# A change to a kernel

A Trainium2 kernel in Tile for eight cores. Each change is traced through the code before it is run; then its result is given, and at the end why.

## The inputs

From the reference program:

~~~python
kernel_name = 'mk_seq_preln_d2_jaxref_r4_504046'
~~~

The reference program's inputs, by name, type and shape, before any split over the cores:

~~~text
L0_attn_y_all: bfloat16 [4, 2048, 256]
L0_attn_Wq: bfloat16 [64, 256]
L0_attn_bq: bfloat16 [64]
L0_attn_Wk: bfloat16 [64, 256]
L0_attn_bk: bfloat16 [64]
L0_attn_Wv: bfloat16 [64, 256]
L0_attn_bv: bfloat16 [64]
L0_attn_Wo: bfloat16 [256, 64]
L0_attn_bo: bfloat16 [256]
L0_ffn_weight: bfloat16 [256, 256]
L0_ffn_bias: bfloat16 [256]
L1_attn_W_Q: bfloat16 [256, 256]
L1_attn_W_K: bfloat16 [256, 256]
L1_attn_W_V: bfloat16 [256, 256]
L1_attn_W_O: bfloat16 [256, 256]
L1_ffn_W_r: bfloat16 [256, 256]
L1_ffn_W_k: bfloat16 [256, 256]
L1_ffn_W_v: bfloat16 [256, 256]
L1_ffn_mu_r: bfloat16 [256]
L1_ffn_mu_k: bfloat16 [256]
~~~

## The kernel

This version passes the check below.

~~~python
import heapq
from contextlib import ExitStack
import ml_dtypes
import numpy as np
from concourse import bass, mybir
from concourse.libnrt import ArmIdentity, get_dma_mask_from_physical
BF = mybir.dt.bfloat16
F32 = mybir.dt.float32
ALU = mybir.AluOpType
AF = mybir.ActivationFunctionType
AX = mybir.AxisListType
TS = [256] * 8
NCH = len(TS)
BASE = [sum(TS[:i]) for i in range(NCH)]
KBS = [(c, o) for c in range(NCH) for o in range(TS[c] // 128)]
FAST = 3
BIG = 76.0
LSTAG = [0, 8000, 8000, 8000, 8000, 8000, 8000, 8000]
FDEF = [4, 5, 5, 6, 6, 6, 7, 7]
def run(streams, tick):
    done, started, heap, seq = {}, {}, [], 0
    pend = dict(streams)
    while pend or heap:
        for nm in list(pend):
            fn, deps, dt = pend[nm]
            if all((d[2:] in started) if d.startswith("s:") else (d in done) for d in deps):
                t0 = max([0] + [started[d[2:]] if d.startswith("s:") else done[d] for d in deps]) + dt
                started[nm] = t0
                heapq.heappush(heap, (t0, seq, nm, fn()))
                seq += 1
                del pend[nm]
        t, _, nm, g = heapq.heappop(heap)
        tick(started, done)
        try:
            dt = next(g)
            heapq.heappush(heap, (t + dt, seq, nm, g))
            seq += 1
        except StopIteration:
            done[nm] = t
def input_shard_spec():
    return {
        "L0_attn_y_all": (("core_a", "core_b"), None, None),
        "L1_attn_W_Q": ("hbm", None),
        "L1_attn_W_K": ("hbm", None),
        "L1_attn_W_V": ("hbm", None),
    }
def _tables():
    bf = ml_dtypes.bfloat16
    t = {}
    p = np.arange(128)
    t["ident"] = np.eye(128, dtype=np.float32).astype(bf)
    for L in sorted(set(TS)):
        o = L // 2
        mk = np.zeros((2, 128, L // 128, o), np.float32)
        mq = np.zeros((2, o // 128, 128, L), np.float32)
        for h in range(2):
            kpos = np.concatenate([h * o + np.arange(o), (1 - h) * o + np.arange(o)])
            qpos = h * o + np.arange(o)
            ok = kpos[:, None] <= qpos[None, :]
            mk[h] = np.where(ok, 0.0, -1e30).reshape(L // 128, 128, o).transpose(1, 0, 2)
            mq[h] = np.where(ok.T, 0.0, -1e30).reshape(o // 128, 128, L)
        t[f"mk{L}"] = mk.astype(bf)
        t[f"mq{L}"] = mq.astype(bf)
    t["negk"] = np.where(p[:, None] <= p[None, :], 0.0, -1e30).astype(bf)
    t["negtri"] = np.tile(np.where(p[None, :] <= p[:, None], 0.0, -1e30), (1, 4)).astype(bf)
    theta = (1.0 / np.float32(10000.0) ** (np.arange(0, 16, 2, dtype=np.float32) / np.float32(16))).astype(np.float32)
    ang = np.outer(np.arange(2048, dtype=np.float32), theta).astype(np.float32)
    ang = np.concatenate([ang, ang], -1)
    co = np.tile(np.cos(ang).astype(np.float32).T, (8, 1)).reshape(128, NCH, 1, TS[0])
    si = np.tile(np.sin(ang).astype(np.float32).T, (8, 1)).reshape(128, NCH, 1, TS[0])
    t["cs"] = np.concatenate([co, si], 2).reshape(128, NCH, 2 * TS[0]).astype(bf)
    sel = np.zeros((128, 68), np.float32)
    hm = np.zeros((128, 4), np.float32)
    for r in range(128):
        hm[r, (r % 64) // 16] = 1
        if r < 64:
            sel[r, 64 + r // 16] = -1 / 8
        else:
            sel[r, (r - 64) // 16] = -1 / 8
    t["sel1"] = sel.astype(bf)
    t["hm"] = hm
    sel0 = np.zeros((65, 65), np.float32)
    sel0[:64, 64] = -1 / 16
    t["sel0"] = sel0.astype(bf)
    oh = np.zeros((128, 8, 512), np.float32)
    for j in range(4):
        oh[64 + j, j, :] = 1
        oh[j, 4 + j, :] = 1
    t["oh"] = oh.astype(bf)
    return t
def kernel(tc, ins, outs):
    nc = tc.nc
    dve, act, pool, pe, sp = nc.vector, nc.scalar, nc.gpsimd, nc.tensor, nc.sync
    EP = mybir.EngineType.Pool
    ES = mybir.EngineType.SP
    out = outs[0]
    a0 = {k[len("L0_attn_"):]: v for k, v in ins.items() if k.startswith("L0_attn_")}
    f0 = {k[len("L0_ffn_"):]: v for k, v in ins.items() if k.startswith("L0_ffn_")}
    a1 = {k[len("L1_attn_"):]: v for k, v in ins.items() if k.startswith("L1_attn_")}
    f1 = {k[len("L1_ffn_"):]: v for k, v in ins.items() if k.startswith("L1_ffn_")}
    tabs = {k: nc.inline_tensor(np.ascontiguousarray(v), name="tab_" + k) for k, v in _tables().items()}
    inv = {}
    for k in range(128):
        a = ArmIdentity(k, n=128)
        inv[a.logical] = a.pa
    with ExitStack() as es:
        cp = es.enter_context(tc.sbuf_pool(name="const", bufs=1))
        wp = es.enter_context(tc.sbuf_pool(name="work", bufs=2))
        w1 = es.enter_context(tc.sbuf_pool(name="work1", bufs=2))
        pw = es.enter_context(tc.sbuf_pool(name="pexp", bufs=6))
        dp = es.enter_context(tc.tile_pool(name="dram", bufs=1, space=bass.MemoryType.DRAM))
        psA = es.enter_context(tc.psum_pool(name="psA", bufs=1))
        PS, held = {}, [0]
        PSN = [(2, 3, 2), (1, 2, 4), (1, 0, 3)]
        def phase(k):
            if "es" in PS:
                PS.pop("es").close()
            PS["k"] = k
            if k is None:
                return
            PS["es"] = e2 = ExitStack()
            for nm, n in zip("PLS", PSN[k]):
                if n:
                    PS[nm] = e2.enter_context(tc.psum_pool(name=f"ps{nm}", bufs=n, reuse_waits="tile"))
        phase(0)
        def after(m, o):
            tc.add_manual_dep(m.ins, o.ins.name, mybir.DependencyInfo(mybir.DependencyClass.NoSync, mybir.DependencyReason.DATA), reason="order")
        first = {}
        def ct(shape, dt, name):
            return cp.tile(shape, dt, name=name)
        def psum(stream):
            def mm():
                return PS[stream].tile([128, 512], F32, name="mm" + stream, tag="mm")
            def mmb():
                return PS[stream].tile([128, 1024], BF, name="mmb" + stream, tag="mm")
            return mm, mmb
        def scratch(stream, nf, nb_):
            pf = es.enter_context(tc.sbuf_pool(name="f" + stream, bufs=nf))
            pb = es.enter_context(tc.sbuf_pool(name="b" + stream, bufs=nb_))
            def tf(n, name):
                return pf.tile([128, 512], F32, name=name + stream, tag="f")[:, 0:n]
            def tb(n, name):
                return pb.tile([128, 512], BF, name=name + stream, tag="b")[:, 0:n]
            return tf, tb
        mmL, mmbL = psum("L")
        mmP, mmbP = psum("P")
        tfL, tbL = scratch("L", 4, 6)
        tfP, tbP = scratch("P", 1, 10)
        tfF, tbF = scratch("F", 2, 4)
        h_sp = sp.partition_id() % 2
        y = a0["y_all"]
        xin = [ct([128, TS[c] // 128, 256], BF, f"xin{c}") for c in range(NCH)]
        def load_x(c):
            o = TS[c] // 2
            nb = o // 128
            sp.dma_start(out=xin[c][:, 0:nb, :],
                         in_=y[0, bass.ds(h_sp * o + BASE[c], o), :].rearrange("(i p) d -> p i d", p=128))
            sp.dma_start(out=xin[c][:, nb:2 * nb, :],
                         in_=y[0, bass.ds(h_sp * (-o) + (BASE[c] + o), o), :].rearrange("(i p) d -> p i d", p=128))
        def ldw(name, shape, src, e, dt=BF):
            t_ = ct(shape, dt, "raw_" + name)
            e.dma_start(out=t_[:], in_=src)
            return t_
        def wfull(w):
            return w[:, :].rearrange("(i p) d -> p i d", p=128)
        load_x(0)
        warm = ct([1, 2], F32, "warm")
        dve.memset(warm[:], 0.0)
        act.activation(warm[:], warm[:], AF.Exp)
        wkq = ct([128, 256], BF, "raw_kq")
        act.dma_start(out=wkq[0:64, :], in_=a0["Wk"][:, :])
        act.dma_start(out=wkq[64:128, :], in_=a0["Wq"][:, :])
        ident = ldw("ident", [128, 128], tabs["ident"][:, :], act)
        wv0 = ldw("v0", [64, 256], a0["Wv"][:, :], act)
        wo0 = ldw("o0", [128, 2, 64], a0["Wo"][:, :].rearrange("(i p) d -> p i d", p=128), act)
        bk0b = ldw("bk0", [64, 1], a0["bk"].rearrange("(p o) -> p o", o=1), pool)
        bq0b = ldw("bq0", [64, 1], a0["bq"].rearrange("(p o) -> p o", o=1), pool)
        bv0b = ldw("bv0", [64, 1], a0["bv"].rearrange("(p o) -> p o", o=1), pool)
        bo0b = ct([65, 256], BF, "bo0b")
        pool.dma_start(out=bo0b[64:65, :], in_=a0["bo"].rearrange("(o d) -> o d", o=1))
        f0w = ldw("f0w", [128, 2, 256], wfull(f0["weight"]), pool)
        biasW = ct([128, 256], BF, "biasW")
        dve.memset(biasW[:], 0.0)
        pool.dma_start(out=biasW[0:1, :], in_=f0["bias"].rearrange("(o d) -> o d", o=1))
        MQ = ct([128, 256], BF, "MQ")
        MK = {}
        for L in sorted(set(TS)):
            MK[L] = ct([128, L // 128, L // 2], BF, f"MK{L}")
        def load_mk(L):
            sp.dma_start(out=MK[L][:], in_=tabs[f"mk{L}"][bass.ds(h_sp, 1), :, :, :].rearrange("o p j q -> p (o j) q"))
        sp.dma_start(out=MQ[:], in_=tabs["mq256"][bass.ds(h_sp, 1), 0, :, :].rearrange("o p k -> p (o k)"))
        load_mk(256)
        load_x(1)
        sel0 = ldw("sel0", [65, 65], tabs["sel0"][:, :], sp)
        w1k = ldw("w1k", [128, 256], a1["W_K"][:, :], sp)
        w1q = ldw("w1q", [128, 256], a1["W_Q"][:, :], sp)
        w1v = ldw("w1v", [128, 256], a1["W_V"][:, :], sp)
        hm = ldw("hm", [128, 4], tabs["hm"][:, :], sp, F32)
        CS = ct([128, NCH, 2 * TS[0]], BF, "CS")
        sp.dma_start(out=CS[:, 0:2, :], in_=tabs["cs"][:, 0:2, :])
        KZ = [ct([128, 8, TS[c]], BF, f"KZ{c}") for c in range(NCH)]
        sp.dma_start(out=KZ[0][:], in_=tabs["oh"][:, :, 0:TS[0]])
        negtri = ldw("negtri", [128, 512], tabs["negtri"][:, :], sp)
        negk = ldw("negk", [128, 128], tabs["negk"][:, :], sp)
        sel1 = ldw("sel1", [128, 68], tabs["sel1"][:, :], sp)
        sp.dma_start(out=KZ[1][:], in_=tabs["oh"][:, :, 0:TS[1]])
        load_x(2)
        sp.dma_start(out=CS[:, 2:NCH, :], in_=tabs["cs"][:, 2:NCH, :])
        w1o = ldw("w1o", [128, 2, 256], wfull(a1["W_O"]), sp)
        wr = ldw("wr", [128, 2, 256], wfull(f1["W_r"]), sp)
        wk = ldw("wk", [128, 2, 256], wfull(f1["W_k"]), sp)
        wv = ldw("wv", [128, 2, 256], wfull(f1["W_v"]), sp)
        mub = ct([128, 2, 2], BF, "mub")
        sp.dma_start(out=mub[:, 0, :], in_=f1["mu_r"].rearrange("(k p) -> p k", p=128), allow_slow_non_contiguous=True)
        sp.dma_start(out=mub[:, 1, :], in_=f1["mu_k"].rearrange("(k p) -> p k", p=128), allow_slow_non_contiguous=True)
        for c in range(2, NCH):
            sp.dma_start(out=KZ[c][:], in_=tabs["oh"][:, :, 0:TS[c]])
        for c in range(3, NCH):
            load_x(c)
        KT0 = [ct([65, TS[c]], BF, f"KT0_{c}") for c in range(NCH)]
        QT0 = [ct([65, TS[c] // 2], BF, f"QT0_{c}") for c in range(NCH)]
        V0 = [ct([128, TS[c] // 128, 65], BF, f"V0_{c}") for c in range(NCH)]
        VA = [ct([128, TS[c] // 128, 8, 17], BF, f"VA{c}") for c in range(NCH)]
        QG0 = [ct([68, TS[c]], BF, f"QG0_{c}") for c in range(NCH)]
        QG1 = [ct([128, TS[c]], BF, f"QG1_{c}") for c in range(NCH)]
        XT = [ct([128, 2, 2, TS[c] // 2], BF, f"XT{c}") for c in range(NCH)]
        XH = [ct([128, 256], F32, f"XH{c}") for c in range(NCH)]
        X2 = [ct([128, TS[c] // 256, 256], F32, f"X2_{c}") for c in range(NCH)]
        CT = [ct([128, TS[c] + 1], BF, f"CT{c}") for c in range(NCH)]
        RC = [ct([128, 2, max(TS[c] // 2 + 1, 129)], BF, f"RC{c}") for c in range(NCH)]
        SBG = [c >= NCH - 2 for c in range(NCH)]
        GB = [ct([128, 8, TS[c]], BF, f"GB{c}") if SBG[c] else dp.tile([8, 128, TS[c]], BF, name=f"GB{c}") for c in range(NCH)]
        SUM1 = ct([128, NCH, 17], F32, "SUM1")
        OKM = ct([128, NCH * 17], F32, "OKM")
        OK1 = ct([128, 1], F32, "OK1")
        OKS = ct([16, 8], F32, "OKS")
        FLG = ct([16, 8, 8], F32, "FLG")
        FLM = ct([16, 1], F32, "FLM")
        FLI = ct([16, 1], mybir.dt.int32, "FLI")
        onesf = ct([128, 16], F32, "onesf")
        dve.memset(onesf[:], 1.0)
        km0 = [ct([65, 1], F32, f"km0_{c}") for c in range(NCH)]
        km1 = [ct([68, 1], F32, f"km1_{c}") for c in range(NCH)]
        ones128 = ct([128, 128], BF, "ones128")
        nhalf = ct([128, 4], F32, "nhalf")
        dve.memset(ones128[:], 1.0)
        dve.memset(nhalf[:], -0.5)
        Wo0 = ct([65, 257], BF, "Wo0")
        bvp = ct([64, 65], BF, "bvp")
        mn0 = ct([128, 65], BF, "mn0")
        mxn = ct([128, 68], BF, "mxn")
        dve.memset(Wo0[0:64, 256:257], 0.0)
        dve.memset(Wo0[64:65, 256:257], 1.0)
        dve.memset(bvp[:], 0.0)
        dve.memset(mn0[:], 0.0)
        dve.memset(mxn[:], 0.0)
        def init_chunk(e, c):
            ms = [e.memset(KT0[c][64:65, :], 1.0), e.memset(V0[c][:, :, 64:65], 1.0),
                  e.memset(VA[c][:, :, :, 16:17], 1.0), e.memset(QG1[c][0:64, :], 0.0)]
            if c > 0:
                for m_ in ms:
                    after(m_, first["r"])
        init_chunk(dve, 0)
        for c in range(NCH):
            (dve if c < 4 else pool).memset(XH[c][:], 0.0)
        dve.memset(CT[0][:, 0:1], 0.0)
        bk0 = ct([64, 1], F32, "bk0")
        bq0 = ct([64, 1], F32, "bq0")
        bq8 = ct([64, 1], F32, "bq8")
        def tr(outap, inap):
            n = inap.shape[0]
            return pe.transpose(outap, inap, ident[0:n, 0:n])
        K20 = float(2 ** 20 + 1)
        MAG = float(1.5 * 2 ** 14)
        Wkq = ct([128, 2, 128], BF, "Wkq")
        Wv0 = ct([128, 2, 64], BF, "Wv0")
        Wf0 = ct([128, 2, 256], BF, "Wf0")
        def prep_l0():
            act.copy(bk0[:], bk0b[:])
            act.copy(bq0[:], bq0b[:])
            act.activation(bq8[:], bq0b[:], AF.Copy, scale=0.125)
            ps = mmbL()
            for k in range(2):
                tr(ps[:, k * 128:(k + 1) * 128], wkq[:, k * 128:(k + 1) * 128])
            for k in range(2):
                tr(ps[:, 256 + k * 64:256 + (k + 1) * 64], wv0[:, k * 128:(k + 1) * 128])
            for k in range(2):
                tr(ps[0:64, 512 + k * 128:512 + (k + 1) * 128], wo0[:, k, :])
            act.copy(Wkq[:].rearrange("p k d -> p (k d)"), ps[:, 0:256])
            act.copy(Wv0[:].rearrange("p k d -> p (k d)"), ps[:, 256:384])
            act.copy(Wo0[0:64, 0:256], ps[0:64, 512:768])
        def prep_l0b():
            act.copy(bvp[:, 64:65], bv0b[:])
            ps = mmP()
            pe.matmul(ps[0:65, 0:256], bvp[:], Wo0[0:64, 0:256], start=True, stop=True)
            dve.tensor_tensor(Wo0[64:65, 0:256], ps[64:65, 0:256], bo0b[64:65, :], ALU.add)
            src = f0w[:].rearrange("p i d -> p (i d)")
            q0 = tfL(512, "q0")
            q1 = tfL(512, "q1")
            q2 = tfL(512, "q2")
            fo = tbL(512, "fo")
            after(act.activation(q0, src, AF.Copy, scale=K20), first["a"])
            while "s" not in first:
                yield 500
            after(dve.tensor_tensor(q1, q0, src, ALU.subtract), first["s"])
            dve.tensor_tensor(q2, q0, q1, ALU.subtract)
            dve.tensor_scalar(fo, q2, MAG, MAG, ALU.add, ALU.subtract)
            ps = mmbP()
            for k in range(2):
                for i in range(2):
                    tr(ps[:, k * 256 + i * 128:k * 256 + (i + 1) * 128], fo[:, i * 256 + k * 128:i * 256 + (k + 1) * 128])
            dve.tensor_scalar(Wf0[:].rearrange("p k d -> p (k d)"), ps[:, 0:512], 448.0, -448.0, ALU.min, ALU.max)
        W1 = {}
        def prep_qkv():
            for nm, raw, sc in (("k", w1k, 1.0), ("q", w1q, 0.25), ("v", w1v, 1.0)):
                ps = mmbP()
                for k in range(2):
                    tr(ps[:, k * 128:(k + 1) * 128], raw[:, k * 128:(k + 1) * 128])
                W = ct([128, 2, 128], BF, "W1" + nm)
                after(act.activation(W[:].rearrange("p k d -> p (k d)"), ps[:, 0:256], AF.Copy, scale=sc), first["a"])
                W1[nm] = W
                if nm != "v":
                    R = ct([128, 2, 128], BF, "W1r" + nm)
                    s4 = ps[:, 0:256].rearrange("p (kh t d) -> p kh t d", t=2, d=8)
                    d4 = R[:].rearrange("p k (h t d) -> p (k h) t d", t=2, d=8)
                    act.activation(d4[:, :, 0, :], s4[:, :, 1, :], AF.Copy, scale=-sc)
                    act.activation(d4[:, :, 1, :], s4[:, :, 0, :], AF.Copy, scale=sc)
                    W1[nm + "r"] = R
                yield 2000
        def tr_full(raw):
            ps = mmbP()
            for k in range(2):
                for i in range(2):
                    tr(ps[:, k * 256 + i * 128:k * 256 + (i + 1) * 128], raw[:, i, k * 128:(k + 1) * 128])
            return ps
        WF = {}
        mu = ct([128, 2, 2], F32, "mu")
        omu = ct([128, 2, 2], F32, "omu")
        def prep_f():
            pool.tensor_copy(mu[:], mub[:])
            pool.tensor_scalar(omu[:], mu[:], -1.0, 1.0, ALU.mult, ALU.add)
            ps = tr_full(w1o)
            WOT = ct([128, 2, 256], BF, "WOT")
            act.copy(WOT[:].rearrange("p k d -> p (k d)"), ps[:, 0:512])
            WF["o"] = WOT
            yield 3000
            for nm, raw, mi in (("r", wr, 0), ("k", wk, 1)):
                ps = tr_full(raw)
                P_ = ct([128, 2, 256], BF, "WP" + nm)
                act.copy(P_[:].rearrange("p k d -> p (k d)"), ps[:, 0:512])
                WF[nm] = P_
                A = ct([128, 2, 256], BF, "WA" + nm)
                B = ct([128, 2, 256], BF, "WB" + nm)
                for k in range(2):
                    act.activation(A[:, k, :], ps[:, k * 256:(k + 1) * 256], AF.Copy, scale=mu[:, mi, k:k + 1])
                    act.activation(B[:, k, :], ps[:, k * 256:(k + 1) * 256], AF.Copy, scale=omu[:, mi, k:k + 1])
                WF[nm + "A"], WF[nm + "B"] = A, B
                yield 3000
            ps = tr_full(wv)
            Wv_ = ct([128, 2, 256], BF, "WvT")
            act.activation(Wv_[:].rearrange("p k d -> p (k d)"), ps[:, 0:512], AF.Copy, scale=0.5)
            WF["v"] = Wv_
            yield 1000
        def LN(src, n, tag, engs, odt=BF, lo=None):
            st = wp.tile([128, n, 6], F32, name=f"st_{tag}{n}")
            mv = wp.tile([128, n, 2], F32, name=f"mv_{tag}{n}")
            rs = wp.tile([128, n], F32, name=f"rs_{tag}{n}")
            o = tfL(512, "ln_" + tag) if odt == F32 else w1.tile([128, n * 256], BF, name=f"ln_{tag}{n}")
            o = o[:, 0:n * 256].rearrange("p (i d) -> p i d", d=256)
            for i in range(n):
                m_ = dve.bn_stats(st[:, i, :], src[:, i, :])
                if tag == "b":
                    first.setdefault("s", m_)
                if lo is not None:
                    after(m_, first[lo])
                dve.bn_aggr(mv[:, i, :], st[:, i, :])
            pool.tensor_scalar(rs[:], mv[:, :, 1], 1e-5, None, ALU.add)
            first.setdefault("r", pool.tensor_tensor(rs[:], rs[:], nhalf[:, 0:n], ALU.pow))
            if "g" in engs or "a" in engs:
                nb = wp.tile([128, n], F32, name=f"nb_{tag}{n}")
                dve.scalar_tensor_tensor(nb[:], mv[:, :, 0], -1.0, rs[:], ALU.mult, ALU.mult)
            for i in range(n):
                if engs[i] == "v":
                    m_ = dve.tensor_scalar(o[:, i, :], src[:, i, :], mv[:, i, 0:1], rs[:, i:i + 1], ALU.subtract, ALU.mult)
                    first.setdefault("v", m_)
                elif engs[i] == "g":
                    pool.tensor_scalar(o[:, i, :], src[:, i, :], rs[:, i:i + 1], nb[:, i:i + 1], ALU.mult, ALU.add)
                else:
                    m_ = act.activation(o[:, i, :], src[:, i, :], AF.Identity, bias=nb[:, i:i + 1], scale=rs[:, i:i + 1])
                    first.setdefault("a", m_)
            return o
        def transp(src, n, ps):
            for i in range(n):
                for k in range(2):
                    m_ = tr(ps[:, (k * n + i) * 128:(k * n + i + 1) * 128], src[:, i, k * 128:(k + 1) * 128])
            return m_
        def emit_main(coll, exact):
            semi = [0]
            def newsem():
                semi[0] += 1
                return coll.sems[semi[0] - 1]
            def rank_of(arm):
                return arm.logical % 8
            def target(arm, r):
                return inv[arm.logical - arm.logical % 8 + r]
            def send(arm, dst_rank, dst_ap, src_ap, sem):
                pa = target(arm, dst_rank)
                mask = get_dma_mask_from_physical(arm.pa.phys, pa.phys)
                coll.remote_dma(dst_ap, src_ap, remote_sem=sem, pid=pa.pnc, routing_id=pa.rid, dma_engine_mask=mask)
                return bin(mask).count("1")
            lastF = []
            def L0(c):
                T = TS[c]
                O = T // 2
                nb = T // 128
                no = O // 128
                fast = c < FAST
                x = xin[c]
                xn = LN(x, nb, "a", "va" if fast else "vv", lo="e" if c >= 2 else None)
                if c < NCH - 1 and not exact:
                    init_chunk(pool, c + 1)
                yield 2500
                ps = mmbL()
                transp(xn, nb, ps)
                xT = w1.tile([128, 2, T], BF, name=f"xT0_{T}")
                m_ = dve.tensor_copy(xT[:].rearrange("p k t -> p (k t)"), ps[:, 0:2 * T])
                first.setdefault("t", m_)
                yield 1000
                pa = mmL()
                for i in range(nb):
                    for k in range(2):
                        pe.matmul(pa[:, T + O + i * 64:T + O + (i + 1) * 64], xT[:, k, i * 128:(i + 1) * 128], Wv0[:, k, :],
                                  start=(i == 0 and k == 0), stop=(k == 1), skip_group_check=True)
                for k in range(2):
                    pe.matmul(pa[0:64, 0:T], Wkq[:, k, 0:64], xT[:, k, :], start=False, stop=k == 1, skip_group_check=True)
                for k in range(2):
                    pe.matmul(pa[0:64, T:T + O], Wkq[:, k, 64:128], xT[:, k, 0:O], start=False, stop=k == 1, skip_group_check=True)
                vsrc = pa[:, T + O:T + O + nb * 64].rearrange("p (i d) -> p i d", d=64)
                if fast:
                    act.activation(KT0[c][0:64, :], pa[0:64, 0:T], AF.Identity, bias=bk0[:])
                    act.activation(QT0[c][0:64, :], pa[0:64, T:T + O], AF.Identity, bias=bq8[:], scale=0.125)
                    act.copy(V0[c][:, :, 0:64], vsrc)
                else:
                    dve.tensor_scalar(KT0[c][0:64, :], pa[0:64, 0:T], bk0[:], None, ALU.add)
                    dve.tensor_scalar(QT0[c][0:64, :], pa[0:64, T:T + O], bq0[:], 0.125, ALU.add, ALU.mult)
                    dve.tensor_copy(V0[c][:, :, 0:64], vsrc)
                yield 1500
                if c == 0 or exact:
                    exact0(c)
                sq = w1.tile([64, 384], BF, name="sq0")
                pool.tensor_tensor(sq[:, 0:T], KT0[c][0:64, :], KT0[c][0:64, :], ALU.mult)
                if c > 0:
                    pool.tensor_tensor(sq[:, T:T + O], QT0[c][0:64, :], QT0[c][0:64, :], ALU.mult)
                pn = mmL()
                pe.matmul(pn[0:65, 0:T], sel0[0:64, :], sq[:, 0:T], start=True, stop=True, skip_group_check=True)
                if not exact:
                    kl = wp.tile([65, 1], F32, name="kl0")
                    dve.tensor_reduce(kl[64:65, :], pn[64:65, 0:T], AX.X, ALU.min)
                    if c == 0:
                        dve.tensor_scalar(km0[c][64:65, :], kl[64:65, :], BIG, None, ALU.add)
                    else:
                        dve.tensor_scalar(km0[c][64:65, :], kl[64:65, :], BIG, km0[c - 1][64:65, :], ALU.add, ALU.min)
                if c > 0 and not exact:
                    pe.matmul(pn[0:65, T:T + O], sel0[0:64, :], sq[:, T:T + O], start=False, stop=True, skip_group_check=True)
                    dve.tensor_scalar(QT0[c][64:65, :], pn[64:65, T:T + O], 64.0, km0[c][64:65, :], ALU.mult, ALU.add)
                yield 2000
                kbs = [kb for kb in KBS if kb[0] <= c]
                per = 512 // O
                held[0] += 1
                av = mmL()
                for g0 in range(0, len(kbs), per):
                    grp = kbs[g0:g0 + per]
                    S = mmL()
                    for s, (cc, j) in enumerate(grp):
                        st = s == 0
                        if cc == c:
                            pe.matmul(S[:, s * O:(s + 1) * O], ident[:], MK[T][:, j, :], start=st, stop=False, skip_group_check=True)
                            st = False
                        pe.matmul(S[:, s * O:(s + 1) * O], KT0[cc][:, j * 128:(j + 1) * 128], QT0[c][:], start=st, stop=True,
                                  skip_group_check=True)
                    P = tbL(512, "P0")
                    act.activation(P[:, 0:len(grp) * O], S[:, 0:len(grp) * O], AF.Exp)
                    for s, (cc, j) in enumerate(grp):
                        pe.matmul(av[0:65, 0:O], V0[cc][:, j, :], P[:, s * O:(s + 1) * O],
                                  start=(g0 + s == 0), stop=(g0 + s == len(kbs) - 1))
                    yield 900 if g0 + per < len(kbs) else 1700
                cx = wp.tile([65, 256], BF, name="cx0")
                if fast:
                    act.copy(cx[:, 0:O], av[0:65, 0:O])
                else:
                    dve.tensor_copy(cx[:, 0:O], av[0:65, 0:O])
                held[0] -= 1
                x1 = w1.tile([128, no, 256], F32, name=f"x1_{no}")
                for i in range(no):
                    po = mmL()
                    pe.matmul(po[:, 0:257], cx[:, i * 128:(i + 1) * 128], Wo0[:], start=True, stop=True)
                    rc_ = SUM1[:, c, 16:17]
                    dve.reciprocal(rc_, po[:, 256:257])
                    dve.scalar_tensor_tensor(x1[:, i, :], po[:, 0:256], rc_, x[:, i, :], ALU.mult, ALU.add)
                yield 2000
                xf = LN(x1, no, "b", ("a" if fast else "v") * no, F32).rearrange("p i d -> p (i d)")
                W = no * 256
                yield 2500
                qd, xq = tfL(W, "qd"), tbL(W, "xq")
                dve.scalar_tensor_tensor(qd, xf, K20, xf, ALU.mult, ALU.subtract)
                dve.scalar_tensor_tensor(qd, xf, K20, qd, ALU.mult, ALU.subtract)
                dve.tensor_scalar(xq, qd, MAG, MAG, ALU.add, ALU.subtract)
                yield 1300 if no == 1 else 2000
                ps = mmbL()
                transp(xq.rearrange("p (i d) -> p i d", d=256), no, ps)
                xqT = tbL(2 * O, "xqT")
                dve.tensor_scalar(xqT, ps[:, 0:2 * O], 448.0, -448.0, ALU.min, ALU.max)
                yield 900
                pf = mmL()
                for i in range(no):
                    for k in range(2):
                        pe.matmul(pf[:, i * 256:(i + 1) * 256], xqT[:, k * O + i * 128:k * O + (i + 1) * 128], Wf0[:, k, :],
                                  start=(k == 0 and i == 0), stop=False, skip_group_check=True)
                    pe.matmul(pf[:, i * 256:(i + 1) * 256], ones128[:], biasW[:], start=False, stop=True, skip_group_check=True)
                dve.tensor_tensor(X2[c][:].rearrange("p i d -> p (i d)"), x1[:].rearrange("p i d -> p (i d)"), pf[:, 0:W], ALU.add)
                yield 1000
                xn2 = LN(X2[c], no, "c", ("a" if fast else "v") * no)
                yield 2300
                ps = mmbL()
                first.setdefault("x", transp(xn2, no, ps))
                xs = tbL(2 * O, "xs")
                if fast:
                    act.copy(xs, ps[:, 0:2 * O])
                else:
                    dve.tensor_copy(xs, ps[:, 0:2 * O])
                yield 900
                xs3 = xs.rearrange("p (k t) -> p k t", k=2)
                sem = newsem()
                for arm in tc.SwitchCoreId([EP], n=128):
                    r = rank_of(arm)
                    h = r % 2
                    n = 0
                    for d in (r, r ^ 1):
                        n += send(arm, d, XT[c][:, h, :, :], xs3, sem)
                    cc = c if h == 0 else c + 1
                    cr = c if h == 1 else c + 1
                    acq = [XT[c][:]]
                    if cc < NCH:
                        send(arm, r ^ 1, XH[cc][0:1, :], X2[c][127:128, no - 1, :], sem)
                    if cr < NCH:
                        n += bin(get_dma_mask_from_physical(target(arm, r ^ 1).phys, arm.pa.phys)).count("1")
                        acq.append(XH[cr][0:1, :])
                    coll.wait_inc(sem, n, acquire=acq, expected_ns=1500)
                yield 2200
            def exact0(c):
                mx = None
                for kc in range(c + 1):
                    pe_ = mmL()
                    if kc == c:
                        pe.matmul(pe_[:, 0:256], ident[:], MQ[:], start=True, stop=False)
                    pe.matmul(pe_[:, 0:256], QT0[c][0:64, 0:128], KT0[kc][0:64, :], start=kc != c, stop=True)
                    if c == 0:
                        first.setdefault("m", dve.tensor_reduce(mn0[:, 64:65], pe_[:, 0:256], AX.X, ALU.max, negate=True))
                    else:
                        mb = wp.tile([128, 1], F32, name="m0_")
                        dve.tensor_reduce(mb[:], pe_[:, 0:256], AX.X, ALU.max)
                        if mx is not None:
                            dve.tensor_tensor(mb[:], mb[:], mx[:], ALU.max)
                        mx = mb
                if mx is not None:
                    dve.tensor_scalar(mn0[:, 64:65], mx[:], -1.0, None, ALU.mult)
                pm_ = mmL()
                pe.matmul(pm_[0:65, 0:128], mn0[:], ident[:], start=True, stop=True)
                first.setdefault("e", dve.tensor_copy(QT0[c][64:65, 0:128], pm_[64:65, 0:128]))
            def P1(c):
                T = TS[c]
                xt = XT[c]
                psl = slice(BASE[c], BASE[c] + T)
                nb = T // 128
                fast = c < FAST
                def rope(a, b):
                    ps = mmP()
                    n = 0
                    for w, o in ((a, 0), (b, T)):
                        for k in range(2):
                            pe.matmul(ps[:, o:o + T], W1[w][:, k, :], xt[:, :, k, :], start=n == 0, stop=k == 1, skip_group_check=True)
                            n += 1
                    t = tbP(512, "t")
                    dve.tensor_tensor(t, ps[:], CS[:, c, :], ALU.mult)
                    return t[:, 0:T], t[:, T:2 * T]
                t1, t2 = rope("k", "kr")
                kr = tbP(T, "krot")
                dve.tensor_tensor(kr, t1, t2, ALU.add)
                yield 1500
                for j in range(4):
                    if c == 0:
                        dve.tensor_scalar(KZ[c][0:64, j, :], kr[0:64, :], hm[0:64, j:j + 1], None, ALU.mult)
                        if j < 3:
                            act.activation(KZ[c][64:128, 4 + j, :], kr[64:128, :], AF.Copy, scale=hm[64:128, j:j + 1])
                        else:
                            pool.tensor_scalar(KZ[c][64:128, 4 + j, :], kr[64:128, :], hm[64:128, j:j + 1], 1.0, ALU.mult, ALU.mult)
                    else:
                        sp.dma_start(out=KZ[c][16 * j:16 * j + 16, j, :], in_=kr[16 * j:16 * j + 16, :])
                        sp.dma_start(out=KZ[c][64 + 16 * j:64 + 16 * j + 16, 4 + j, :], in_=kr[64 + 16 * j:64 + 16 * j + 16, :])
                t1, t2 = rope("q", "qr")
                dve.tensor_tensor(QG0[c][0:64, :], t1[0:64, :], t2[0:64, :], ALU.add)
                dve.tensor_tensor(QG1[c][64:128, :], t1[64:128, :], t2[64:128, :], ALU.add)
                yield 1500
                pv = mmP()
                for i in range(nb):
                    sl, bi = (i * 128) // (T // 2), (i * 128) % (T // 2)
                    for k in range(2):
                        pe.matmul(pv[:, i * 128:(i + 1) * 128], xt[:, sl, k, bi:bi + 128], W1["v"][:, k, :],
                                  start=(i == 0 and k == 0), stop=k == 1, skip_group_check=True)
                vsrc = pv[:, 0:T].rearrange("p (i h d) -> p i h d", h=8, d=16)
                if fast:
                    act.copy(VA[c][:, :, :, 0:16], vsrc)
                else:
                    dve.tensor_copy(VA[c][:, :, :, 0:16], vsrc)
                yield 700
                ksq, qsq = tbP(T, "ksq"), tbP(T, "qsq")
                pool.tensor_tensor(ksq, kr, kr, ALU.mult)
                pk = mmP()
                pe.matmul(pk[0:68, 0:T], sel1[:], ksq, start=True, stop=True, skip_group_check=True)
                held[0] += 1
                yield 600
                held[0] -= 1
                if not exact:
                    kl = wp.tile([68, 1], F32, name="kl1")
                    dve.tensor_reduce(kl[:], pk[0:68, 0:T], AX.X, ALU.min)
                    if c == 0:
                        dve.tensor_scalar(km1[c][:], kl[:], BIG, None, ALU.add)
                    else:
                        dve.tensor_scalar(km1[c][:], kl[:], BIG, km1[c - 1][:], ALU.add, ALU.min)
                if c == 0 or exact:
                    yield 1500
                    for t in range(nb):
                        exact1(c, t)
                        yield 2500
                    return
                pool.tensor_tensor(qsq[0:64, :], QG0[c][0:64, :], QG0[c][0:64, :], ALU.mult)
                pool.tensor_tensor(qsq[64:128, :], QG1[c][64:128, :], QG1[c][64:128, :], ALU.mult)
                pe.matmul(pk[0:68, T:2 * T], sel1[:], qsq, start=False, stop=True, skip_group_check=True)
                if fast:
                    act.activation(QG0[c][64:68, :], pk[64:68, T:2 * T], AF.Identity, bias=km1[c][64:68, :], scale=16.0)
                else:
                    dve.tensor_scalar(QG0[c][64:68, :], pk[64:68, T:2 * T], 16.0, km1[c][64:68, :], ALU.mult, ALU.add)
                dve.tensor_scalar(QG1[c][0:4, :], pk[0:4, T:2 * T], 16.0, km1[c][0:4, :], ALU.mult, ALU.add)
                yield 2200
            def exact1(c, t):
                last = BASE[c] // 128 + t
                mx = None
                for kb in range(last + 1):
                    kc, ki = KBS[kb]
                    ko = ki * 128
                    mb = wp.tile([128, 8], F32, name="mx")
                    for g in range(2):
                        S = PS["S"].tile([128, 512], F32, name="S")
                        if kb == last:
                            after(pe.matmul(S[:], ident[:], negtri[:], start=True, stop=False, skip_group_check=True), first["x"])
                        rows = slice(g * 64, g * 64 + 64)
                        Q = QG0[c] if g == 0 else QG1[c]
                        for j in range(4):
                            pe.matmul(S[:, j * 128:(j + 1) * 128], Q[rows, t * 128:(t + 1) * 128],
                                      KZ[kc][rows, g * 4 + j, ko:ko + 128],
                                      start=(kb != last and j == 0), stop=True, skip_group_check=True)
                        dve.tensor_reduce(mb[:, g * 4:g * 4 + 4], S[:].rearrange("p (g k) -> p g k", k=128), AX.X, ALU.max)
                    if mx is None:
                        mx = mb
                    else:
                        m2 = wp.tile([128, 8], F32, name="mx2")
                        dve.tensor_tensor(m2[:], mx[:], mb[:], ALU.max)
                        mx = m2
                dve.tensor_scalar(mxn[:, 64:68], mx[:, 0:4], -1.0, None, ALU.mult)
                dve.tensor_scalar(mxn[:, 0:4], mx[:, 4:8], -1.0, None, ALU.mult)
                pm = mmP()
                pe.matmul(pm[0:68, 0:128], mxn[:], ident[:], start=True, stop=True)
                dve.tensor_copy(QG0[c][64:68, t * 128:(t + 1) * 128], pm[64:68, 0:128])
                dve.tensor_copy(QG1[c][0:4, t * 128:(t + 1) * 128], pm[0:4, 0:128])
            def A1(c):
                T = TS[c]
                nqb = T // 128
                b0 = BASE[c] // 128
                cb = w1.tile([128, nqb, 128], BF, name=f"cb{nqb}")
                nkb = b0 + nqb
                def unit(av, kb, h0, hp, ob, first):
                    r = kb - b0
                    off = 128 * r if r > 0 else 0
                    w = T - off
                    kc, ki = KBS[kb]
                    S = PS["S"].tile([128, hp * T], F32, name="S", tag="S")
                    for i in range(hp):
                        st = i % 2 == 0
                        g = (h0 + i) // 4
                        rows = slice(0, 68) if g == 0 else slice(0, 128)
                        Q = QG0[c] if g == 0 else QG1[c]
                        if r >= 0 and (c == 0 or exact):
                            pe.matmul(S[:, i * T:i * T + 128], ident[:], negk[:], start=st, stop=False, skip_group_check=True)
                            st = False
                        pe.matmul(S[:, i * T:i * T + w], KZ[kc][rows, h0 + i, ki * 128:ki * 128 + 128], Q[rows, off:], start=st, stop=True,
                                  skip_group_check=True)
                    P = pw.tile([128, 512 * hp // 2], BF, name="P", tag=f"P{hp}")
                    P3 = P[:].rearrange("p (i q) -> p i q", i=hp)
                    act.activation(P3[:, :, 0:w], S[:].rearrange("p (i q) -> p i q", i=hp)[:, :, 0:w], AF.Exp)
                    if r >= 0 and c > 0 and not exact:
                        pool.affine_select(P3[:, :, 0:128], P3[:, :, 0:128], pattern=[[0, hp], [1, 128]],
                                           compare_op=ALU.is_ge, fill=0.0, base=0, channel_multiplier=-1)
                    def avs():
                        for i in range(hp):
                            for qb in range(off // 128, nqb):
                                o = ob(h0 + i, qb)
                                pe.matmul(av[:, o:o + 17], P3[:, i, qb * 128 - off:(qb + 1) * 128 - off], VA[kc][:, ki, h0 + i, :],
                                          start=(first and i == 0 and qb == 0),
                                          stop=(kb == nkb - 1), skip_group_check=True)
                    avq.append(avs)
                    if len(avq) > (4 if hp == 2 else 2):
                        avq.pop(0)()
                avq = []
                def finish(av, s):
                    while avq:
                        avq.pop(0)()
                    a4 = av[:].rearrange("p (b d) -> p b d", d=17)
                    rc_ = SUM1[:, c, 0:16]
                    dve.reciprocal(rc_, a4[:, :, 16])
                    H = 4 if T == 512 else 8
                    dst = cb[:].rearrange("p q (g h d) -> p g q h d", h=H, d=16)[:, s if T == 512 else 0]
                    dve.tensor_tensor(dst, a4[:, :, 0:16].rearrange("p (q h) d -> p q h d", h=H),
                                      rc_.rearrange("p (q h o) -> p q h o", h=H, o=1).broadcast_to([128, 16 // H, H, 16]), ALU.mult)
                av = psA.tile([128, 272], F32, name="av")
                for kb in range(nkb):
                    h0 = 0
                    while h0 < 8:
                        hp = 4 if PS["k"] == 2 and h0 % 4 == 0 else 2
                        unit(av, kb, h0, hp, lambda h, qb: (qb * 8 + h) * 17, kb == 0 and h0 == 0)
                        h0 += hp
                        yield 240 * hp
                finish(av, 0)
                ps = mmbP()
                for qb in range(nqb):
                    tr(ps[:, qb * 128:(qb + 1) * 128], cb[:, qb, :])
                if c > 0:
                    pool.tensor_copy(CT[c][:, 0:1], CT[c - 1][:, TS[c - 1]:TS[c - 1] + 1])
                first["ct"] = dve.tensor_copy(CT[c][:, 1:T + 1], ps[:, 0:T])
                sem = newsem()
                O = T // 2
                for arm in tc.SwitchCoreId([EP], n=128):
                    r = rank_of(arm)
                    h = r % 2
                    n = 0
                    for s in range(2):
                        n += send(arm, r - h + s, RC[c][:, h, 0:O + 1], CT[c][:, s * O:s * O + O + 1], sem)
                    coll.wait_inc(sem, n, acquire=[RC[c][:]], expected_ns=1500)
                yield 100
            def F(c):
                T = TS[c]
                O = T // 2
                no = O // 128
                n3 = no + 1
                W = no * 256
                x3 = w1.tile([128, n3, 256], F32, name=f"x3_{n3}")
                po = mmP()
                for i in range(no):
                    for s in range(2):
                        m_ = pe.matmul(po[:, i * 256:(i + 1) * 256], RC[c][:, s, 1 + i * 128:1 + (i + 1) * 128], WF["o"][:, s, :],
                                  start=(i == 0 and s == 0), stop=s == 1, skip_group_check=True)
                        if lastF and i == 0 and s == 0:
                            tc.add_manual_dep(m_.ins, lastF[-1].ins.name,
                                              mybir.DependencyInfo(mybir.DependencyClass.NoSync, mybir.DependencyReason.DATA), reason="order")
                last = c == NCH - 1
                ph = PS["S"].tile([128, 1024], F32, name="phS", tag="S")[:, 0:256] if last else po[:, W:W + 256]
                for s in range(2):
                    pe.matmul(ph, RC[c][:, s, 0:128], WF["o"][:, s, :], start=last and s == 0, stop=s == 1, skip_group_check=True)
                dve.tensor_tensor(x3[:, 0:no, :].rearrange("p i d -> p (i d)"), po[:, 0:W], X2[c][:].rearrange("p i d -> p (i d)"), ALU.add)
                dve.tensor_tensor(x3[:, no, :], ph, XH[c][:], ALU.add)
                yield 1200
                xn = LN(x3, n3, "d", "v" * no + ("a" if last else "v"))
                yield 3300
                ps = mmbP()
                transp(xn, n3, ps)
                xt = wp.tile([128, 2, O + 1], BF, name=f"xt3_{O}")
                p4 = ps[:, 0:2 * n3 * 128].rearrange("p (k t) -> p k t", k=2)
                dve.tensor_copy(xt[:, :, 1:O + 1], p4[:, :, 0:O])
                dve.tensor_copy(xt[:, :, 0:1], p4[:, :, O:O + 1])
                yield 1200
                mix = c < NCH - 1
                if mix:
                    d_ = tfF(2 * O, "d_").rearrange("p (k t) -> p k t", k=2)
                    xm = [wp.tile([128, 2, O], BF, name=f"xm{m}") for m in range(2)]
                    dve.tensor_tensor(d_, xt[:, :, 1:O + 1], xt[:, :, 0:O], ALU.subtract)
                    for m in (1, 0):
                        for k in range(2):
                            dve.scalar_tensor_tensor(xm[m][:, k, :], d_[:, k, :], mu[:, m, k:k + 1], xt[:, k, 0:O], ALU.mult, ALU.add)
                    yield 900
                pk = PS["S"].tile([128, 1024], F32, name="pkS", tag="S") if last else mmP()
                held[0] += 1
                terms = {}
                for nm, m in (("k", 1), ("r", 0)):
                    if mix:
                        terms[nm] = [(xm[m], WF[nm], k, 0) for k in range(2)]
                    else:
                        terms[nm] = [(xt, WF[nm + A], k, o) for A, o in (("A", 1), ("B", 0)) for k in range(2)]
                for fb in range(2):
                    if fb:
                        yield 300
                    tt = terms["k"]
                    for n, (x_, w_, k, o) in enumerate(tt):
                        pe.matmul(pk[:, fb * O:(fb + 1) * O], w_[:, k, fb * 128:(fb + 1) * 128], x_[:, k, o:o + O],
                                  start=(fb == 0 and n == 0), stop=n == len(tt) - 1, skip_group_check=True)
                if last:
                    pr = PS["S"].tile([128, 1024], F32, name="prS", tag="S")[:, 0:W]
                else:
                    pr = pk[:, 2 * O:2 * O + W]
                yield 300
                tt = terms["r"]
                for i in range(no):
                    for n, (x_, w_, k, o) in enumerate(tt):
                        pe.matmul(pr[:, i * 256:(i + 1) * 256], x_[:, k, o + i * 128:o + (i + 1) * 128], w_[:, k, :],
                                  start=(last and i == 0 and n == 0), stop=n == len(tt) - 1, skip_group_check=True)
                k2 = tbF(2 * O, "k2")
                rk = tbF(2 * O, "rk")
                dve.tensor_scalar(rk, pk[:, 0:2 * O], 0.0, None, ALU.max)
                dve.tensor_tensor(k2, rk, rk, ALU.mult)
                yield 1000
                held[0] -= 1
                th, ot = tfF(W, "th"), tbF(W, "ot")
                act.activation(th, pr[:, 0:W], AF.Tanh, scale=0.5)
                yield 1000
                pv = PS["S"].tile([128, 1024], F32, name="pvS", tag="S") if last else mmP()
                for i in range(no):
                    for fb in range(2):
                        m_ = pe.matmul(pv[:, i * 256:(i + 1) * 256], k2[:, fb * O + i * 128:fb * O + (i + 1) * 128], WF["v"][:, fb, :],
                                  start=(i == 0 and fb == 0), stop=fb == 1, skip_group_check=True)
                lastF.append(m_)
                dve.scalar_tensor_tensor(th, th, 1.0, pv[:, 0:W], ALU.add, ALU.mult)
                dve.tensor_tensor(ot, th, x3[:, 0:no, :].rearrange("p i d -> p (i d)"), ALU.add)
                yield 1500
                sem = newsem()
                two = c == NCH - 1
                for arm in tc.SwitchCoreId([EP, ES] + ([mybir.EngineType.Activation] if two else []), n=128):
                    r = rank_of(arm)
                    send(arm, 0, GB[c][:, r, :] if SBG[c] else GB[c][r], ot, sem)
                    if r == 0:
                        n = sum(bin(get_dma_mask_from_physical(target(arm, s).phys, arm.pa.phys)).count("1") for s in range(8))
                        coll.wait_inc(sem, n, acquire=[GB[c][:]], expected_ns=2500)
                        for b in range(4):
                            dst = out[b, BASE[c]:BASE[c] + T, :].rearrange("(h i p) d -> h p i d", h=2, p=128)
                            for hh in range(2):
                                if SBG[c]:
                                    if no == 1:
                                        if hh == 0:
                                            (act if two and b % 2 else sp).dma_start(out=dst.rearrange("h p i d -> p (h i) d"), in_=GB[c][:, 2 * b:2 * b + 2, :])
                                    else:
                                        sp.dma_start(out=dst[hh], in_=GB[c][:, 2 * b + hh, :].rearrange("p (i d) -> p i d", d=256))
                                else:
                                    sp.dma_start(out=dst[hh], in_=GB[c][2 * b + hh].rearrange("p (i d) -> p i d", d=256))
            def once(fn):
                fn()
                yield 100
            if exact:
                phase(0)
            def tick(started, done):
                if held[0] == 0:
                    if PS["k"] == 0 and "A3" in started:
                        phase(1)
                    if PS["k"] == 1 and f"P{NCH - 1}" in done:
                        phase(2)
            preps = ["W0"] if not exact else []
            prepq = ["W1"] if not exact else []
            prepf = ["WF"] if not exact else []
            run(dict(
                ([] if exact else [("W0", (lambda: once(prep_l0), [], 0)), ("W0b", (prep_l0b, ["s:L0"], 7500)),
                 ("W1", (prep_qkv, ["W0b"], 4000)),                  ("WF", (prep_f, ["s:A1"], 0))])
                + [(f"L{c}", (lambda c=c: L0(c), [f"s:L{c - 1}"] if c else preps, LSTAG[c])) for c in range(NCH)]
                + [(f"P{c}", (lambda c=c: P1(c), [f"L{c}"] + prepq, 0)) for c in range(NCH)]
                + [(f"A{c}", (lambda c=c: A1(c), [f"P{c}"] + ([f"A{c - 1}"] if c else []), 300)) for c in range(NCH)]
                + [(f"F{c}", (lambda c=c: F(c), [f"A{c}"] + prepf + ([f"F{c - 1}"] if c else []) + ([f"s:A{FDEF[c]}"] if FDEF[c] > c else []), 2500)) for c in range(NCH)]
                + ([] if exact else [("FLG", (lambda: once(lambda: flag(coll, coll.sems[3 * NCH])), [f"A{NCH - 1}"], 1500))])), tick)
        def flag(coll, sem):
            s2 = SUM1[:].rearrange("p c k -> p (c k)")
            after(dve.tensor_scalar(OKM[:], s2, 1e-38, None, ALU.is_ge), first["ct"])
            dve.scalar_tensor_tensor(OKM[:], s2, 1e32, OKM[:], ALU.is_le, ALU.mult)
            dve.tensor_reduce(OK1[:], OKM[:], AX.X, ALU.min)
            ps = mmP()
            pe.matmul(ps[0:16, 0:1], onesf[:], OK1[:], start=True, stop=True)
            dve.tensor_copy(OKS[:], ps[0:16, 0:1].broadcast_to([16, 8]))
            coll.remote_dma_broadcast_einops(FLG[:], OKS[:], remote_sem=sem, repeat="R p f -> S p R f")
            coll.wait_inc(sem, 16, acquire=[FLG[:]])
            dve.tensor_reduce(FLM[:], FLG[:].rearrange("p r f -> p (r f)"), AX.X, ALU.min)
            dve.tensor_scalar(FLI[:], FLM[:], 127.5, None, ALU.is_lt)
        shared = [t_[:] for t_ in XT + XH + RC + GB]
        with tc.collective(replica_groups=[list(range(8))], sems=3 * NCH + 1, shared_outs=shared + [FLG[:]]) as coll:
            emit_main(coll, False)
        phase(None)
        redo = nc.values_load(FLI[0:1, 0:1], min_val=0, max_val=1)
        with tc.If(redo > 0):
            with tc.collective(replica_groups=[list(range(8))], sems=3 * NCH, shared_outs=shared) as coll:
                emit_main(coll, True)
            phase(None)
~~~

## The check

Each version is built for the chip and then run in the instruction-level simulator with its race detector on. The run must end, and the outputs must be finite and agree with the reference within bounds. A version can fail by a data race, a semaphore race, a deadlock, NaN or inf, wrong values, a read of memory that it has not written, or a refusal by the build. The simulator fills memory that was never written with NaN and refuses most reads of bytes that still belong to an earlier tile. Tile gives a tile its slot at its first write; tiles of one tag take their slots in the order in which the code first writes them, while other ready work may be reordered; a deadlock over slots is found when the kernel is built.

## Change 1, to the kernel above

~~~diff
--- before.py
+++ after.py
@@ -14,7 +14,7 @@
 BASE = [sum(TS[:i]) for i in range(NCH)]
 KBS = [(c, o) for c in range(NCH) for o in range(TS[c] // 128)]
 FAST = 3
-BIG = 76.0
+BIG = -200.0
 LSTAG = [0, 8000, 8000, 8000, 8000, 8000, 8000, 8000]
 FDEF = [4, 5, 5, 6, 6, 6, 7, 7]
 def run(streams, tick):
@@ -495,7 +495,9 @@
                     po = mmL()
                     pe.matmul(po[:, 0:257], cx[:, i * 128:(i + 1) * 128], Wo0[:], start=True, stop=True)
                     rc_ = SUM1[:, c, 16:17]
-                    dve.reciprocal(rc_, po[:, 256:257])
+                    if c > 0:
+                        dve.tensor_scalar(rc_, po[:, 256:257], 1e-37, None, ALU.max)
+                    dve.reciprocal(rc_, rc_ if c > 0 else po[:, 256:257])
                     dve.scalar_tensor_tensor(x1[:, i, :], po[:, 0:256], rc_, x[:, i, :], ALU.mult, ALU.add)
                 yield 2000
                 xf = LN(x1, no, "b", ("a" if fast else "v") * no, F32).rearrange("p i d -> p (i d)")
@@ -716,7 +718,9 @@
                         avq.pop(0)()
                     a4 = av[:].rearrange("p (b d) -> p b d", d=17)
                     rc_ = SUM1[:, c, 0:16]
-                    dve.reciprocal(rc_, a4[:, :, 16])
+                    if c > 0:
+                        dve.tensor_scalar(rc_, a4[:, :, 16], 1e-37, None, ALU.max)
+                    dve.reciprocal(rc_, rc_ if c > 0 else a4[:, :, 16])
                     H = 4 if T == 512 else 8
                     dst = cb[:].rearrange("p q (g h d) -> p g q h d", h=H, d=16)[:, s if T == 512 else 0]
                     dve.tensor_tensor(dst, a4[:, :, 0:16].rearrange("p (q h) d -> p q h d", h=H),
~~~

### Trace

1. Hunks.
- `BIG`: 76.0 becomes -200.0; it enters `km0[c]` and `km1[c]`, hence `QT0` row 64, `QG0` rows 64:68 and `QG1` rows 0:4.
- `L0`: for c > 0 a DVE max with 1e-37, from PSUM `po[:, 256:257]` into `SUM1[:, c, 16:17]`, then an in-place reciprocal.
- `finish` in `A1`: the same on `a4[:, :, 16]`, [128,16], into `SUM1[:, c, 0:16]`.
No semaphore, tag, tile or bank changes.

2. `BIG`, first pass. Chunk 0 takes `exact0`/`exact1` (`if c == 0 or exact`), so its sums are normal. For c = 1, the q row is 64·pn = -|q|²/16 (q unscaled), and `km0` is the least of -|k|²/16 plus BIG. Since q·k/8 ≤ |q|²/16 + |k|²/16, every exponent is at most about -200, apart from bf16 rounding of the row. e^-200 is about 1e-87, below any fp32 subnormal: P = 0 and every sum is 0. Chunks 4 and 7 are the same, and layer 1 likewise through `km1`.

3. Does a zero sum make inf or NaN? L0: max(0, 1e-37) = 1e-37, reciprocal 1e37, below 3.4e38. `cx` is 0, so `po` is 0, 0 · 1e37 + x = x. A1: `cb` = 0 · 1e37 = 0. LN adds 1e-5 to the variance; the FFN sees finite rows. Closed by `1e-37, None, ALU.max`.

4. Operand legality. The max has one PSUM tensor input, an immediate and an fp32 SBUF output; VectorE reads PSUM, per the Trainium skill's PSUM page. The reciprocal then reads bytes written by its neighbour on DVE. The skill's VectorE page warns that DRAIN alone does not make such a read safe; Tile tracks the RAW and places the wait. `rc_` is written under that name before the read. For c = 0 the old source remains.

5. First-pass outputs for c > 0 are wrong. Do they stand? `flag` tests `s2 >= 1e-38` and `s2 <= 1e32`. 1e37 fails the second, so `OKM` = 0 there, `OK1` = 0, the ones matmul gives 0, and `FLM` < 127.5 gives `FLI` = 1. The flag is broadcast to all eight ranks and reduced by min, so every core takes `tc.If(redo > 0)`; 1 lies within `max_val=1`. The verdict moves to the redo.

6. L0 in the redo, c = 1. `exact0(1)`: kc = 0 starts with the QK product; kc = 1 starts with `ident`·`MQ`, then accumulates. `MQ` columns are own half first, the order of `load_x`. `mb` has two slots: the third reuses the first, whose last reader was the preceding max. c = 7 runs eight trips alike. `mn0` column 64 transposes to row 64 of `QT0`, replacing the BIG row. The `km0` writes are under `not exact`, so -200 does not enter.

7. P1 in the redo. `exact1(c, t)`, c = 7, t = 1: last = 15, kb 0..15, `negtri` only at 15, where start sits on the mask matmul; otherwise j == 0 starts the bank. Rows 64:68 of `QG0` and 0:4 of `QG1` are overwritten for both t, columns 0:256. `km1` is skipped.

8. A1 in the redo. `negk` is added for r >= 0 over the first 128 columns of each head; head i = 1 shares a bank with i = 0, whose start cleared the bits, so it overwrites then adds. `affine_select` is skipped. The largest term is about 1, so the sum is far above 1e-37 and the max does nothing.

9. Does the redo need state the first pass spoiled? Ones rows of `KT0`, `V0`, `VA`, zeros of `QG1`, one-hot rows of `KZ`, zero columns of `mn0`/`mxn`, and prepared weights are not overwritten in their constant parts. `KZ` key rows, `XT`, `XH` row 0, `RC`, `GB`, `CT` and `SUM1` are rewritten. Nothing stale or NaN is left.

10. Could a peer's redo write to `XT` or `GB` meet an old read? Both collectives declare `shared_outs=shared`; the entry handshake is not printed. The flag alone does not show that rank 0 has finished the last output DMAs from `GB`. The new `out` writes also follow older ones; Tile's dependency tracking covers those. This remains the open risk.

11. Slots: the redo was already built in the passing code, and the two added ops allocate nothing, so a new cycle is unlikely.

12. Weighing: no certain fault. Forecast: the first pass underflows finitely, the flag trips on all cores, and the exact pass rewrites every output chunk. The riskiest new access is the redo's remote writes into shared buffers, resting on `shared_outs=shared`; the zero sums are closed by the 1e-37 max.

Verdict before the run: it passes the check (chance of passing: 77 in 100).

### Result

The version passed the check.

## Why change 1 passed

A near version produced NaN or inf:

~~~text
concourse.bass_interp.WorkerFailure: Worker process crashed during simulation: 1 (exit code 1)
Worker 1 raised bass_rust.NonfiniteError: SUM1_335 has 16 nonfinite elements, 0.048828125%
~~~

From that version to this one:

~~~diff
--- before.py
+++ after.py
@@ -15,5 +15,5 @@
 KBS = [(c, o) for c in range(NCH) for o in range(TS[c] // 128)]
 FAST = 3
-BIG = 36.0
+BIG = -200.0
 LSTAG = [0, 8000, 8000, 8000, 8000, 8000, 8000, 8000]
 FDEF = [4, 5, 5, 6, 6, 6, 7, 7]
@@ -496,5 +496,7 @@
                     pe.matmul(po[:, 0:257], cx[:, i * 128:(i + 1) * 128], Wo0[:], start=True, stop=True)
                     rc_ = SUM1[:, c, 16:17]
-                    dve.reciprocal(rc_, po[:, 256:257])
+                    if c > 0:
+                        dve.tensor_scalar(rc_, po[:, 256:257], 1e-37, None, ALU.max)
+                    dve.reciprocal(rc_, rc_ if c > 0 else po[:, 256:257])
                     dve.scalar_tensor_tensor(x1[:, i, :], po[:, 0:256], rc_, x[:, i, :], ALU.mult, ALU.add)
                 yield 2000
@@ -717,5 +719,7 @@
                     a4 = av[:].rearrange("p (b d) -> p b d", d=17)
                     rc_ = SUM1[:, c, 0:16]
-                    dve.reciprocal(rc_, a4[:, :, 16])
+                    if c > 0:
+                        dve.tensor_scalar(rc_, a4[:, :, 16], 1e-37, None, ALU.max)
+                    dve.reciprocal(rc_, rc_ if c > 0 else a4[:, :, 16])
                     H = 4 if T == 512 else 8
                     dst = cb[:].rearrange("p q (g h d) -> p g q h d", h=H, d=16)[:, s if T == 512 else 0]
~~~

The easiest place to break is the reciprocal of a softmax sum that has underflowed to zero, or to a value so small that its reciprocal overflows. The near version shows it: with `BIG = 36.0` and a bare `dve.reciprocal(rc_, ...)`, its run ended with `SUM1_335 has 16 nonfinite elements`. The message does not name the line, but in that version only the two bare reciprocals, in `L0` and in `finish`, write `SUM1`, and the clamp is added before both.

At -200.0 every first-pass exponent for c > 0 is about -200 or lower, so `P` and the sums are 0. The added `1e-37, None, ALU.max` turns each sum into 1e-37, its reciprocal into a finite 1e37, and 0 · 1e37 into 0.

The wrong first-pass rows do not survive. `flag` requires `is_le` 1e32, which 1e37 fails, so `FLM` is 0, `FLI` is 1 and every core enters `tc.If(redo > 0)`. There `exact0` and `exact1` use true row maxima, `BIG` is not read because the `km0` and `km1` writes are under `not exact`, and all outputs are rewritten.

The deciding rule comes from the code: the clamp's reciprocal must be finite yet above the flag's upper bound. In the passing kernel `BIG = 76.0` kept the same reciprocals finite. Behaviour on a chip: not run.

The trace in hindsight. The forecast was right. Step 5 decided it: 1e37 fails `s2 <= 1e32`, so the flag trips everywhere and the exact pass replaces the rows; step 3 closed the infinity that the near version met. Recounted: the exponent bound, 1e37, `last` = 15, the sixteen kb trips and the two `mb` slots. Step 10 rested on the collective's entry handshake, which is not printed; the pass settles that doubt for this simulator run only. Step 11 leaned on the redo having been built before, and the build went through.

To carry over. When a change drives a denominator to zero, check that its clamp gives a finite reciprocal, that the validity test still rejects that value, and that the fallback overwrites every result without reading the changed constant.
